# A change to a kernel

A Trainium2 kernel in raw Bass. Each change is traced through the code before it is run; then its result is given, and at the end why.

## The inputs

From the reference program:

~~~python
kernel_name = 'mk_hybrid_d1_jaxref_r8_7b8462'
~~~

The reference program's inputs, by name, type and shape:

~~~text
L0_attn_a_x: float32 [2, 1024, 128]
L0_attn_a_Wq: float32 [128, 1024]
L0_attn_a_Wkv: float32 [128, 128]
L0_attn_a_Wout: float32 [1024, 128]
L0_attn_a_bout: float32 [128]
L0_attn_a_rel_emb: float32 [32, 16]
L0_attn_b_qkv_w: float32 [128, 384]
L0_attn_b_qkv_b: float32 [384]
L0_attn_b_w1_write: float32 [128, 64]
L0_attn_b_w2_write: float32 [128, 64]
L0_attn_b_w1_read: float32 [128, 64]
L0_attn_b_w2_read: float32 [128, 64]
L0_attn_b_kv_geo_w: float32 [128, 256]
L0_attn_b_out_w: float32 [128, 128]
L0_attn_b_out_b: float32 [128]
L0_attn_b_kv_gate: float32 []
L0_attn_b_mem_scale: float32 [16]
L0_attn_b_decay_logits: float32 [16]
L0_ffn_router_w: float32 [128, 8]
L0_ffn_w1: float32 [8, 128, 512]
L0_ffn_b1: float32 [8, 512]
L0_ffn_w2: float32 [8, 512, 128]
L0_ffn_b2: float32 [8, 128]
~~~

## The kernel

This version passes the check below. Parts that the changes do not touch are left out, as marked.

~~~python
import numpy as np
import concourse.bass as bass
from concourse import mybir
from contextlib import ExitStack
F32 = mybir.dt.float32
F32R = mybir.dt.float32r
BF16 = mybir.dt.bfloat16
I32 = mybir.dt.int32
ALU = mybir.AluOpType
ACT = mybir.ActivationFunctionType
AX = mybir.AxisListType
P = 128
BATCH, SEQ, D = 2, 1024, 128
TOK = BATCH * SEQ
TILES = TOK // P
QT = SEQ // P
BANK = 512
BLK = BANK // P
# ... lines 19 to 22 left out
BIAS_W = 2 * P
BIAS_M = P + BIAS_W - 1
B_HEADS, B_DH = 16, 8
GRP = 4
REP = P // (GRP * B_DH)
PAIRS = 21
ROWS = 7 * B_HEADS
# ... lines 30 to 35 stand in the diff
    def __call__(self, ins):
        self.n += 1
        ins.then_inc(self.sem, 1)
        self.eng.wait_ge(self.sem, self.n)
class Phase:
# ... lines 41 to 45 left out
    def sem(self, name):
        sem = self.ctx.enter_context(self.nc.semaphore(f"{self.name}_{name}"))
        self.used.append(sem)
        return sem
    def psum(self, name, shape):
        return self.ctx.enter_context(self.nc.psum_tensor(f"{self.name}_{name}", shape, F32))
    def sb(self, name, shape, dt=F32):
        return self.ctx.enter_context(self.nc.sbuf_tensor(f"{self.name}_{name}", shape, dt))
# ... lines 54 to 57 left out
        for sem in self.used:
            self.nc.sync.sem_clear(sem)
        return out
def layernorm(nc, name, X, xn, xnT, ident, router=None, logit=None, beside=None):
    with Phase(nc, name) as ph:
        stats, mv = ph.sb("stats", [P, TILES, 6]), ph.sb("mv", [P, TILES, 2])
        var, dev, rstd = ph.sb("var", [P, TILES]), ph.sb("dev", [P, TILES]), ph.sb("rstd", [P, TILES])
        bank = [ph.psum(f"bank{i}", [P, BANK]) for i in range(TILES // BLK)]
        chain, var_ready, dev_ready = ph.sem("chain"), ph.sem("var_ready"), ph.sem("dev_ready")
        xn_ready, turned, copied = ph.sem("xn_ready"), ph.sem("turned"), ph.sem("copied")
        block = ph.block()
# ... lines 69 to 71 left out
        def _(dve):
            link = Chain(dve, chain)
            nc.vector.memset(xnT[:, :, 0:1], 0.0)
            for i in range(TILES):
                ins = nc.vector.bn_stats(stats[:, i, :], X[:, i, :])
            link(ins)
            for i in range(TILES):
                ins = nc.vector.bn_aggr(mv[:, i, :], stats[:, i, :])
            link(ins)
            nc.vector.tensor_scalar(var[:, :], mv[:, :, 1], EPS, None, ALU.add).then_inc(var_ready, 1)
# ... lines 82 to 88 stand in the diff
            act.wait_ge(var_ready, 1)
            nc.scalar.activation(dev[:, :], var[:, :], ACT.Sqrt).then_inc(dev_ready, 1)
            for g in range(TILES // BLK):
                act.wait_ge(turned, g + 1)
                b, at = g // (QT // BLK), 1 + (g % (QT // BLK)) * BANK
                nc.scalar.activation(xnT[:, b, at:at + BANK], bank[g][:, :], ACT.Copy).then_inc(copied, 1)
        @block.tensor
        def _(pe):
# ... lines 97 to 103 stand in the diff
                if i % BLK == 0:
                    pe.wait_ge(copied, i // BLK + 1)
                at = 1 + (i % QT) * P
                nc.tensor.matmul(logit[:, i, :], xnT[:, i // QT, at:at + P], router[:, :], start=True, stop=True)
def attention_a(nc, name, xnT, wq, KH, KL, Vd, bias_near, woa, X, ident, loaded, biased, copies, beside):
# ... lines 109 to 112 left out
    RING, SLOTS_S = 3, 3
# ... lines 114 to 147 left out
    slot, kinds = {}, []
# ... lines 149 to 152 left out
    with Phase(nc, name) as ph:
        score = [ph.psum(f"score{i}", [P, 2 * BANK]) for i in range(2)]
        bank = [ph.psum(f"slot{i}", [P, BANK]) for i in range(SLOTS_S)]
# ... lines 156 to 170 left out
        block = ph.block()
# ... lines 172 to 185 left out
        def _(pe):
# ... lines 187 to 215 left out
            def turn(g, i, half):
                dst = open_slot(slot["ab"[half], (g, i)])
                if i == 0:
                    pe.wait_ge(exp_done, (g + 1) * HS)
                for jj in range(BLK):
                    ins = nc.tensor.transpose(dst[:, jj * P:(jj + 1) * P], probs(g)[:, 2 * jj + half, i * P:(i + 1) * P], ident[:, :])
                ins.then_inc(slot_filled, 1)
# ... lines 223 to 271 left out
        def _(dve):
# ... lines 273 to 307 left out
            def add(g):
# ... lines 309 to 409 left out
def attention_b(nc, name, QS4, KS4, V9, O_all, ident, hmask, ones_r, ident_bf, later_bf, cols):
# ... lines 411 to 414 left out
    PER = len(S_STEPS)
# ... lines 416 to 419 left out
    RING, SLOTS_S = 4, 3
# ... lines 421 to 443 left out
    slot = {}
# ... lines 445 to 452 left out
    with Phase(nc, name) as ph:
        st = ph.psum("st", [P, GRP, BANK])
        bank = [ph.psum(f"slot{i}", [P, BANK]) for i in range(SLOTS_S)]
# ... lines 456 to 469 left out
        block = ph.block()
# ... lines 471 to 482 left out
        def _(pe):
# ... lines 484 to 501 left out
            def scores_t(n, pair):
# ... lines 503 to 509 left out
                for a in (2 * pair, 2 * pair + 1):
                    rows = slice(a * 32, (a + 1) * 32)
                    nc.tensor.matmul(st[:, a, lo:], KS4[rows, g, k0:k0 + P], QS4[rows, g, q0:q0 + BANK - lo], start=True, stop=False)
            def shifts_t(n, pair):
# ... lines 514 to 517 left out
                for a in (2 * pair, 2 * pair + 1):
                    rows = slice(a * 32, (a + 1) * 32)
# ... lines 520 to 535 left out
            def turn(u, blocks):
                dst = open_slot(u)
                for j in range(HALF):
                    ins = nc.tensor.transpose(dst[:, j * P:(j + 1) * P], blocks[:, j, :], ident[:, :])
                ins.then_inc(slot_filled, 1)
# ... lines 541 to 621 left out
        def _(act):
# ... lines 623 to 629 left out
            for n in range(0, STEPS + 1):
# ... lines 631 to 633 left out
                if n >= 1 and ends_chunk(n - 1):
                    i = chunks_before[n - 1]
                    act.wait_ge(pv_done, n)
                    if i >= 2:
                        act.wait_ge(slot_filled, slot["out", chunk_ends[i - 2]] + 1)
                    nc.scalar.activation(OT[i % 2][:, :], pv[:, :], ACT.Copy).then_inc(out_ready, 1)
        @block.gpsimd
        def _(pool):
            def query_alone(j):
                b, g = j // QT // NG, j // QT % NG
                at = b * SEQ + j % QT * P
                if j >= RING:
                    last = max(m for m in range((j - RING) // QT * PER, ((j - RING) // QT + 1) * PER) if tile_of(m) == j - RING)
                    pool.wait_ge(slot_filled, slot["s", last, GRP - 1] + 1)
                nc.gpsimd.tensor_tensor(alone[j % RING][:, :, :], QS4[:, g, at:at + P].bitcast(F32).unsqueeze(1).to_broadcast([P, GRP, P]),
                                        hmask.unsqueeze(2).to_broadcast([P, GRP, P]), ALU.mult).then_inc(q_alone, 1)
# ... lines 650 to 662 left out
def project_out(nc, name, O_all, blocks, w_out, bias, X, ident):
    with Phase(nc, name) as ph:
        pt = [ph.psum(f"pt{i}", [P, BANK]) for i in range(4)]
        y_ps = [ph.psum(f"y{i}", [P, BANK]) for i in range(2)]
        oT = [ph.sb(f"oT{i}", [P, blocks, P]) for i in range(2)]
        turned, y_done, y_used = ph.sem("turned"), ph.sem("y_done"), ph.sem("y_used")
        moved_act, biased = ph.sem("moved_act"), ph.sem("biased")
        block = ph.block()
# ... lines 671 to 674 left out
        def _(pe):
            def turn(i):
                for c in range(per):
                    n = i * per + c
                    if n >= 4:
                        pe.wait_ge(moved_act, n - 3)
                    for j in part(c):
                        ins = nc.tensor.transpose(pt[n % 4][:, (j % BLK) * P:(j % BLK + 1) * P],
                                                  O_all[:, i, j * P:(j + 1) * P], ident[:, :])
                    ins.then_inc(turned, 1)
            turn(0)
            for i in range(TILES):
# ... lines 687 to 694 left out
                ins.then_inc(y_done, 1)
        @block.scalar
        def _(act):
            for i in range(TILES):
                if i >= 2:
                    act.wait_ge(y_done, i - 1)
                for c in range(per):
                    act.wait_ge(turned, i * per + c + 1)
                    w = P * len(part(c))
                    nc.scalar.activation(oT[i % 2][:, c * BLK:c * BLK + len(part(c)), :].rearrange("p j q -> p (j q)"),
                                         pt[(i * per + c) % 4][:, 0:w], ACT.Copy).then_inc(moved_act, 1)
        @block.vector
        def _(dve):
            nc.vector.tensor_tensor(X[:, :, :], X[:, :, :], bias[:, :].unsqueeze(1).to_broadcast([P, TILES, D]),
                                    ALU.add).then_inc(biased, 1)
            dve.wait_ge(biased, 1)
            for i in range(TILES):
                dve.wait_ge(y_done, i + 1)
                nc.vector.tensor_tensor(X[:, i, :], X[:, i, :], y_ps[i % 2][:, 0:D], ALU.add).then_inc(y_used, 1)
def prepare_a(nc, xnT, wkv, KH, KL, Vd, beside):
    with Phase(nc, "prep_a") as ph:
# ... lines 716 to 718 left out
        block = ph.block()
        beside(block)
        @block.tensor
        def _(pe):
            for g in range(4):
                b, at = g // 2, 1 + (g % 2) * BANK
                nc.tensor.matmul(kp[g][:, :], wkv[:, 0, :], xnT[:, b, at:at + BANK],
                                 start=True, stop=True).then_inc(k_done, 1)
            for i in range(TILES):
                at = 1 + (i % QT) * P
                ins = nc.tensor.matmul(vp[i // BLK][:, (i % BLK) * P:(i % BLK + 1) * P],
                                       xnT[:, i // QT, at:at + P], wkv[:, 1, :], start=True, stop=True)
                if i % BLK == BLK - 1:
                    ins.then_inc(v_done, 1)
        @block.scalar
        def _(act):
            for g in range(4):
                act.wait_ge(k_done, g + 1)
                nc.scalar.activation(KH[:, g * BANK:(g + 1) * BANK], kp[g][:, :], ACT.Copy).then_inc(high, 1)
            for g in range(4):
                act.wait_ge(v_done, g + 1)
                nc.scalar.activation(Vd[:, g * BLK:(g + 1) * BLK, :].rearrange("p t d -> p (t d)"), vp[g][:, :], ACT.Copy)
        @block.vector
        def _(dve):
            for g in range(4):
# ... lines 744 to 750 stand in the diff
        a, ex, mask = ph.sb("a", [P, TILES, E]), ph.sb("ex", [P, TILES, E]), ph.sb("mask", [P, TILES, E])
        mask_bf = ph.sb("mask_bf", [P, TILES, E], BF16)
        tot, run, one = ph.sb("tot", [P, TILES, E]), ph.sb("run", [P, TILES, E]), ph.sb("one", [P, TILES])
        m1, m2, pos = ph.sb("m1", [P, TILES]), ph.sb("m2", [P, TILES]), ph.sb("pos", [P, TILES])
        keep, row = ph.sb("keep", [P, TILES]), ph.sb("row", [P, TILES])
        chain, shifted, exped = ph.sem("chain"), ph.sem("shifted"), ph.sem("exped")
        masked, counted = ph.sem("masked"), ph.sem("counted")
        block = ph.block()
# ... lines 759 to 761 left out
        def _(pe):
            pe.wait_ge(masked, 1)
            flat = mask_bf[:, :, :].rearrange("p t e -> p (t e)")
            nc.tensor.matmul(count[:, :, :].rearrange("p t e -> p (t e)"), upper[:, :], flat, start=True, stop=True)
            nc.tensor.matmul(total[:, :, :].rearrange("p t e -> p (t e)"), ones_bf[:, :], flat,
                             start=True, stop=True).then_inc(counted, 1)
        @block.scalar
        def _(act):
            act.wait_ge(shifted, 1)
            nc.scalar.activation(ex[:, :, :], a[:, :, :], ACT.Exp).then_inc(exped, 1)
        @block.vector
# ... lines 773 to 778 stand in the diff
            link(nc.vector.tensor_reduce(m2[:, :], ex[:, :, :], AX.X, ALU.add))
            link(nc.vector.tensor_reduce(m1[:, :], ex[:, :, :], AX.X, ALU.max))
            link(nc.vector.reciprocal(keep[:, :], m2[:, :]))
            link(nc.vector.tensor_tensor(gate[:, :], m1[:, :], keep[:, :], ALU.mult))
# ... lines 783 to 796 left out
            link(nc.vector.tensor_tensor(a[:, :, :], mask[:, :, :], ebase[:, :, :], ALU.mult))
            link(nc.vector.tensor_reduce(row[:, :], a[:, :, :], AX.X, ALU.add))
            link(nc.vector.tensor_scalar(keep[:, :], pos[:, :], float(CAP), None, ALU.is_le))
            link(nc.vector.tensor_tensor(row[:, :], row[:, :], pos[:, :], ALU.add))
            link(nc.vector.tensor_tensor(row[:, :], row[:, :], spare[:, :], ALU.subtract))
# ... lines 802 to 963 stand in the diff
    WT = 2 * QT
    with Phase(nc, "geo") as ph:
        G = ph.sb("G", [P, BATCH, 2, QT, 2, 4, H])
        T1, T2 = ph.sb("T1", [P, BATCH, WT, 6, H]), ph.sb("T2", [P, BATCH, WT, 6, H])
        L = ph.sb("L", [P, BATCH, WT, 9, H])
# ... lines 969 to 974 left out
        bank = [ph.psum(f"bank{i}", [P, BANK]) for i in range(7)]
# ... lines 976 to 978 left out
        turned, used, scored = ph.sem("turned"), ph.sem("used"), ph.sem("scored")
        nz, ez, dec_exp = ph.sem("nz"), ph.sem("ez"), ph.sem("dec_exp")
        decay_b = row_decay[0:ROWS, 0:1].to_broadcast([ROWS, BANK])
        block = ph.block()
        LINE = ((0, 1), (0, 2), (0, 3), (2, 3), (1, 3), (1, 2))
        order = [(b, g, w, c) for b in range(BATCH) for g in range(3) for w in range(2) for c in range(2)]
        PER = len(order) // BATCH
        @block.gpsimd
        def _(pool):
            constants()
        @block.tensor
        def _(pe):
# ... lines 991 to 1007 left out
            for n, (b, g, w, c) in enumerate(order):
# ... lines 1009 to 1018 left out
                ins.then_inc(turned, 1)
# ... lines 1020 to 1024 left out
        def _(act):
            nc.scalar.activation(dec_e[0:ROWS, :], decay_logits[0:ROWS, :], ACT.Exp, scale=-1.0).then_inc(dec_exp, 1)
            for i in range(TILES // 2):
                act.wait_ge(g_done, i + 1)
                b, t = i // (QT // 2), 2 * (i % (QT // 2))
                nc.scalar.activation(G[:, b, :, t:t + 2, :, :, :].rearrange("p w t a c h -> p t w (a c h)"),
                                     bank[i % 7][:, :].rearrange("p (t w k) -> p t w k", t=2, w=2), ACT.Copy).then_inc(g_moved, 1)
            for b in range(BATCH):
                act.wait_ge(lines, b + 1)
                nc.scalar.activation(T1[:, b, :, :, :].rearrange("p n c h -> p n (c h)"),
                                     L[:, b, :, 0:6, :].rearrange("p n c h -> p n (c h)"), ACT.Square).then_inc(squared, 1)
            for b in range(BATCH):
                act.wait_ge(nz, b + 1)
                nc.scalar.activation(e1[:, b * QT:(b + 1) * QT, :], z[:, b * QT:(b + 1) * QT, :], ACT.Exp, scale=-1.0).then_inc(ez, 1)
        @block.vector
        def _(dve):
# ... lines 1041 to 1053 left out
            def products(b):
# ... lines 1055 to 1062 left out
                for w in range(2):
                    rows, o = slice(w * QT, (w + 1) * QT), 3 * w
# ... lines 1065 to 1067 left out
                for w in range(2):
                    rows, o, n = slice(w * QT, (w + 1) * QT), 3 * w, 0
# ... lines 1070 to 1076 left out
            def scan(b, g):
                n = (b * 3 + g) * 4
                m = M[g % 2]
                for c in range(2):
                    dve.wait_ge(turned, n + c + 1)
# ... lines 1082 to 1091 left out
            def weigh(b):
                dve.wait_ge(scored, b + 1)
                rows = slice(b * QT, (b + 1) * QT)
                nc.vector.tensor_tensor(z[:, rows, :], s_ps[:, rows, :], scale_row[:, :].unsqueeze(1).to_broadcast([P, QT, H]),
                                        ALU.mult).then_inc(nz, 1)
            def gates(b):
                rows = slice(b * QT, (b + 1) * QT)
# ... lines 1099 to 1120 left out
def prepare_b(nc, xnT, w_kv, kv_bias, w_q, q_bias, gate, QS4, KS4, V9, hi_sign, lo_q, lo_k, ident):
    H = B_HEADS
    NG = H // GRP
    with Phase(nc, "prep_b") as ph:
# ... lines 1125 to 1135 left out
        block = ph.block()
# ... lines 1137 to 1162 left out
        def _(act):
            def high_keys(i):
                act.wait_ge(k_done, i + 1)
                nc.scalar.activation(KS4[:, :, i * P:(i + 1) * P], k_ps[i % 2][:, :].rearrange("p (g t) -> p g t", g=NG),
                                     ACT.Copy, scale=hi_sign[:, 1:2]).then_inc(k_high, 1)
            act.wait_ge(shifted, 1)
            for i in range(TILES):
# ... lines 1170 to 1176 left out
                nc.scalar.activation(QS4[:, g, t * BANK:(t + 1) * BANK], q[i % 4][:, :], ACT.Copy, scale=hi_sign[:, 0:1]).then_inc(q_high, 1)
# ... lines 1178 to 1182 left out
        def _(dve):
            nc.vector.tensor_scalar(q_shift[:, :], q_bias[:, :], -(B_DH ** -0.5), None, ALU.mult).then_inc(shifted, 1)
            def repeat(i):
# ... lines 1186 to 1188 left out
                nc.vector.tensor_copy(rep[i % 2][:, :, :, :, :].rearrange("p g a r d -> p (g a) r d"),
                                      kv[:, i, 0, :, :].unsqueeze(2).to_broadcast([P, H, REP, B_DH])).then_inc(rep_done, 1)
            def low(i):
# ... lines 1192 to 1194 left out
                nc.vector.scalar_tensor_tensor(dst, q[i % 4][:, :], lo_q, dst.bitcast(F32), ALU.mult, ALU.add).then_inc(q_low, 1)
                dve.wait_ge(k_high, i + 1)
                dst = KS4[:, :, i * P:(i + 1) * P]
                nc.vector.scalar_tensor_tensor(dst, k_ps[i % 2][:, :].rearrange("p (g t) -> p g t", g=NG), lo_k,
                                               dst.bitcast(F32), ALU.mult, ALU.add).then_inc(k_free, 1)
            for i in range(TILES):
                dve.wait_ge(kv_done, i + 1)
                nc.vector.tensor_tensor(kv[:, i, :, :, :].rearrange("p a h d -> p (a h d)"), kv_ps[i % 2][:, :],
                                        kv_bias[:, :], ALU.add).then_inc(kv_read, 1)
# ... lines 1204 to 1211 left out
        def _(pool):
            link = Chain(pool, pool_chain)
            nc.gpsimd.memset(V9[:, :, :, B_DH:], 1.0)
            for i in range(TILES):
                pool.wait_ge(kv_read, i + 1)
                for a in range(2):
                    geo = kv[:, i, 2 + a, :, :]
                    ins = nc.gpsimd.tensor_tensor(geo, geo, gate[:, i, :].unsqueeze(2).to_broadcast([P, H, B_DH]), ALU.mult)
                link(ins)
                nc.gpsimd.tensor_tensor(kv[:, i, 0, :, :], kv[:, i, 0, :, :], kv[:, i, 2, :, :], ALU.add).then_inc(keyed, 1)
                nc.gpsimd.tensor_tensor(V9[:, i, :, 0:B_DH], kv[:, i, 1, :, :], kv[:, i, 3, :, :], ALU.add)
# ... lines 1223 to 1228 left out
def tables():
# ... lines 1230 to 1238 left out
    put("prio", np.tile(E - np.arange(E), (P, TILES)))
    put("ebase", np.tile(CAP * np.arange(E), (P, TILES)))
# ... lines 1241 to 1248 left out
    copy = (r // B_DH) % REP
# ... lines 1250 to 1266 left out
    return t
def build(nc, t, out):
    ctx = ExitStack()
    with ctx:
        def sb(name, shape, dt=F32):
# ... lines 1272 to 1278 stand in the diff
        upper_bf, ones_bf = sb("upper_bf", [P, P], BF16), sb("ones_bf", [P, P], BF16)
        wkv = sb("wkv", [P, 2, 2, A_DH])
        woa, bouta = sb("woa", [P, A_HEADS * A_DH // P, D]), sb("bouta", [P, D])
        router, b1T = sb("router", [P, E]), sb("b1T", [P, FB, E])
        w_geo, qkvw, geow = sb("w_geo", [P, 4, 4 * B_HEADS]), sb("qkvw", [P, 3 * D]), sb("geow", [P, 2 * D])
        w_kv, w_q = sb("w_kv", [P, BANK]), sb("w_q", [P, B_HEADS // GRP, P])
        kv_bias, q_bias = sb("kv_bias", [P, BANK]), sb("q_bias", [P, B_HEADS // GRP])
        wob, boutb = sb("wob", [P, 1, D]), sb("boutb", [P, D])
# ... lines 1287 to 1293 stand in the diff
        KH, KL = (attn.enter_context(nc.sbuf_tensor(n, [P, TOK], F32R)) for n in ("KH", "KL"))
        Vd = attn.enter_context(nc.sbuf_tensor("Vd", [P, TILES, P], F32))
        wqa = attn.enter_context(nc.sbuf_tensor("wqa", [P, A_HEADS * A_DH], F32))
        bias_near = attn.enter_context(nc.sbuf_tensor("bias_near", [P, A_HEADS, BANK], F32))
        ph = attn.enter_context(Phase(nc, "setup"))
# ... lines 1299 to 1301 left out
        g_stored, zfill, late, small = (ph.sem(n) for n in ("g_stored", "zfill", "late", "small"))
        tables_ready, biased, cleared = ph.sem("tables_ready"), ph.sem("biased"), ph.sem("cleared")
        expanded = [ph.sem(f"expanded{i}") for i in range(2)]
        first = ExitStack()
        LATE = 10 + 4
        g_ps = first.enter_context(nc.psum_tensor("g", [P, BANK], F32))
        block = first.enter_context(nc.Block())
        @block.sync
        def _(sp):
            sp.dma_start(X[:, :, :], t["x"].rearrange("b (t p) d -> p (b t) d", p=P)).then_inc(loaded, 16)
            sp.dma_start(tab[:, :], t["table"]).then_inc(loaded, 16)
            sp.dma_start(rel[0:BUCKETS, :], t["rel_emb"]).then_inc(loaded, 16)
            for i in range(2):
                sp.dma_start(wkv[:, i, :, :], bass.AP(tensor=t["Wkv"].tensor, offset=i * A_DH, ap=[[2 * A_DH, P], [0, 2], [1, A_DH]])
                             ).then_inc(loaded, 16)
            sp.wait_ge(loaded, 16 * 5)
        @block.tensor
        def _(pe):
            pe.wait_ge(loaded, 16 * 5)
            pe.wait_ge(zeroed, 1)
            lo, hi = COLS["bucket"]
            nc.tensor.matmul(g_ps[0:A_HEADS, 0:BIAS_M], rel[:, :], tab[0:BUCKETS + 1, lo:hi], start=True, stop=True).then_inc(g_done, 1)
        @block.vector
        def _(dve):
# ... lines 1326 to 1331 stand in the diff
            nc.vector.tensor_copy(ones_bf[:, :], col["ones"])
        first.close()
        def fills(block):
            @block.sync
            def _(sp):
                sp.wait_ge(g_ready, 1)
                sp.dma_start(by_dist_dram[:, :], g_sb[:, :]).then_inc(g_stored, 16)
                sp.wait_ge(g_stored, 16)
                sp.dma_start(wqa[:, :], t["Wq"]).then_inc(tables_ready, 16)
                for i in range(2):
                    heads = slice(i * A_HEADS // 2, (i + 1) * A_HEADS // 2)
                    sp.dma_start(bias_dram[:, :].rearrange("(h p) w -> h p w", p=P)[heads],
                                 bass.AP(tensor=by_dist_dram, offset=heads.start * BIAS_M + P - 1,
                                         ap=[[BIAS_M, A_HEADS // 2], [-1, P], [1, BIAS_W]])).then_inc(expanded[i], 16)
        def bias_stored(block):
            @block.sync
            def _(sp):
                for i in range(2):
                    heads = slice(i * A_HEADS // 2, (i + 1) * A_HEADS // 2)
                    sp.wait_ge(expanded[i], 16)
                    sp.dma_start(bias_near[:, heads, BANK - BIAS_W:], bias_dram[:, :].rearrange("(h p) w -> p h w", p=P)[:, heads, :]).then_inc(tables_ready, 16)
# ... lines 1353 to 1359 left out
                ):
                    sp.dma_start(dst, src).then_inc(late, 16)
        def last_loads(block):
            @block.sync
            def _(sp):
                for h in range(ROWS // B_HEADS):
                    sp.dma_start(decay[h * B_HEADS:(h + 1) * B_HEADS, :], t["decay_logits"].rearrange("(h a) -> h a", a=1)).then_inc(small, 16)
                for a in range(GRP):
                    for r in range(REP):
                        sp.dma_start(q_bias[a * 32 + r * B_DH:a * 32 + (r + 1) * B_DH, :],
                                      bass.AP(tensor=t["qkv_b"].tensor, offset=a * B_DH, ap=[[1, B_DH], [GRP * B_DH, B_HEADS // GRP]]), allow_slow_non_contiguous=True
                                      ).then_inc(small, 16)
# ... lines 1372 to 1384 stand in the diff
            nc.gpsimd.tensor_copy(w_kv[:, 0:2 * D], qkvw[:, D:]).then_inc(cleared, 1)
            nc.gpsimd.tensor_copy(w_kv[:, 2 * D:], geow[:, :]).then_inc(cleared, 1)
            nc.gpsimd.tensor_copy(w_q[:, :, :].rearrange("p g (a r d) -> p (g a) r d", a=GRP, r=REP),
                                  qkvw[:, 0:D].rearrange("p (h d) -> p h d", h=B_HEADS).unsqueeze(2).to_broadcast([P, B_HEADS, REP, B_DH])).then_inc(cleared, 1)
            pool.wait_ge(cleared, 4)
            w_lines = geow[:, :].rearrange("p (w a c h) -> p w a c h", w=2, a=2, c=4)
            for i in range(4):
                nc.gpsimd.tensor_copy(w_lines[:, i % 2, i // 2, :, :].rearrange("p c h -> p h c"),
                                      w_geo[:, i, :].rearrange("p (h c) -> p h c", c=4)).then_inc(cleared, 1)
            pool.wait_ge(cleared, 8)
# ... lines 1395 to 1411 stand in the diff
            ones_r = a.enter_context(nc.sbuf_tensor("ones_r", [P, P], F32R))
            ident_bf, later_bf = (a.enter_context(nc.sbuf_tensor(n, [P, P], BF16)) for n in ("ident_bf", "later_bf"))
            cols = [a.enter_context(nc.sbuf_tensor(f"cols{i}", [P, QT, P], F32)) for i in range(2)]
            def constants():
                nc.gpsimd.tensor_copy(ones_r[:, :], col["ones"])
# ... lines 1417 to 1422 left out
            QS4, KS4 = (a.enter_context(nc.sbuf_tensor(n, [P, B_HEADS // GRP, TOK], F32R)) for n in ("QS4", "KS4"))
            V9 = a.enter_context(nc.sbuf_tensor("V9", [P, TILES, B_HEADS, 32], F32))
            O = a.enter_context(nc.sbuf_tensor("Ob", [P, TILES, D], F32))
            lo = COLS["low"][0]
            prepare_b(nc, xnT, w_kv, kv_bias, w_q, q_bias, gate_b, QS4, KS4, V9, col["sign"],
# ... lines 1428 to 1434 stand in the diff
            @block.sync
            def _(sp):
                sp.dma_start(out.rearrange("b (t p) d -> p (b t) d", p=P), X[:, :, :]).then_inc(stored, 16)
                sp.wait_ge(stored, 16)
def kernel(**inputs):
# ... lines 1440 to 1455 left out
~~~

## The check

Each version is built for the chip and then run in the instruction-level simulator with its race detector on. The run must end, and the outputs must be finite and agree with the reference within bounds. A version can fail by a data race, a semaphore race, a deadlock, NaN or inf, wrong values, a read of memory that it has not written, or a refusal by the build. The simulator fills memory that was never written with NaN and refuses most reads of bytes that still belong to an earlier tile. The race detector takes semaphore waits and drains, with what follows from them, as order. Queue order serves between TensorE's matmuls and transposes, except in the row-tile case below; on another engine it does not order a compute instruction's write after an earlier compute instruction's read, whatever the distance. It also counts as data races, when nothing orders them, two engines on one PSUM bank and 32-partition quadrant, reads included; two matmuls from different row tiles of one tiling mode into one bank and quadrant; and two Pool instructions in which different Q7 cores both read or both write the same 16 partitions, the cores being counted from each operand's start partition. A wait on an engine's compute instruction covers its earlier compute instructions. Most reads of SBUF or PSUM bytes last written under another tensor's name are refused, padding included.

## Change 1, to the kernel above

~~~diff
--- before.py
+++ after.py
@@ -30,6 +30,7 @@
 E, F, CAP = 8, 512, TOK // 8
 FB = F // P
 SLOTS = E * CAP
+DW = D + 4
 class Chain:
     def __init__(self, eng, sem):
         self.eng, self.sem, self.n = eng, sem, 0
@@ -82,7 +83,7 @@
             dve.wait_ge(dev_ready, 1)
             link(nc.vector.reciprocal(rstd[:, :], dev[:, :]))
             for i in range(TILES):
-                nc.vector.tensor_scalar(xn[:, i, :], X[:, i, :], mv[:, i, 0:1], rstd[:, i:i + 1],
+                nc.vector.tensor_scalar(xn[:, i, 0:D], X[:, i, :], mv[:, i, 0:1], rstd[:, i:i + 1],
                                         ALU.subtract, ALU.mult).then_inc(xn_ready, 1)
         @block.scalar
         def _(act):
@@ -97,7 +98,7 @@
             for i in range(TILES):
                 pe.wait_ge(xn_ready, i + 1)
                 j = i % BLK
-                ins = nc.tensor.transpose(bank[i // BLK][:, j * P:(j + 1) * P], xn[:, i, :], ident[:, :])
+                ins = nc.tensor.transpose(bank[i // BLK][:, j * P:(j + 1) * P], xn[:, i, 0:D], ident[:, :])
                 if j == BLK - 1:
                     ins.then_inc(turned, 1)
             for i in range(TILES if router is not None else 0):
@@ -744,7 +745,7 @@
                 dve.wait_ge(high, g + 1)
                 nc.vector.tensor_tensor(KL[:, g * BANK:(g + 1) * BANK], kp[g][:, :],
                                         KH[:, g * BANK:(g + 1) * BANK].bitcast(F32), ALU.subtract)
-def route(nc, name, logit, consts, slot, gate):
+def route(nc, name, logit, consts, slot, gate, token):
     upper, ones_bf, prio, ebase, spare = consts
     with Phase(nc, name) as ph:
         count, total = (ph.psum(n, [P, BANK // E, E])[:, 0:TILES, :] for n in ("count", "total"))
@@ -773,6 +774,7 @@
         def _(dve):
             link = Chain(dve, chain)
             nc.vector.memset(one[:, :], 1.0)
+            nc.vector.tensor_scalar(token, spare[:, :], -(SLOTS + 1.0), None, ALU.add)
             link(nc.vector.tensor_reduce(m1[:, :], logit[:, :, :], AX.X, ALU.max))
             nc.vector.tensor_tensor(a[:, :, :], logit[:, :, :], wide(m1), ALU.subtract).then_inc(shifted, 1)
             dve.wait_ge(exped, 1)
@@ -802,162 +804,128 @@
             link(nc.vector.tensor_tensor(row[:, :], row[:, :], keep[:, :], ALU.mult))
             link(nc.vector.tensor_tensor(row[:, :], row[:, :], spare[:, :], ALU.add))
             nc.vector.tensor_scalar(slot[:, :], row[:, :], -1.0, None, ALU.add)
-def experts(nc, name, xn, X, slot, gate, b1T, b2_dram, w1_dram, w2_dram, xe_dram, ye_dram, ident):
+def experts(nc, name, xn, X, slot, gate, b1T, w1, w2, b2, weights, xe_dram, ye_dram, ident):
     with Phase(nc, name) as ph:
-        NW = 2
-        w1 = [ph.sb(f"w1_{i}", [P, F]) for i in range(NW)]
-        w2 = [ph.sb(f"w2_{i}", [P, FB, D]) for i in range(NW)]
-        b2 = [ph.sb(f"b2_{i}", [P, D]) for i in range(NW)]
-        xe = [ph.sb(f"xe{i}", [P, 2, D]) for i in range(NW)]
-        xeT = [ph.sb(f"xeT{i}", [P, CAP]) for i in range(NW)]
-        hT = [ph.sb(f"hT{i}", [P, FB, CAP]) for i in range(NW)]
-        ye = [ph.sb(f"ye{i}", [P, 2, D]) for i in range(NW)]
+        RING = 2
+        xe = ph.sb("xe", [P, SLOTS // P, DW])
+        xeT = [ph.sb(f"xeT{i}", [P, CAP]) for i in range(RING)]
+        hT = [ph.sb(f"hT{i}", [P, FB, CAP]) for i in range(RING)]
+        ye = [ph.sb(f"ye{i}", [P, 2, D]) for i in range(RING)]
         back = ph.sb("back", [P, TILES, D])
-        t_ps = [ph.psum(f"t{i}", [P, BANK])[:, 0:CAP] for i in range(2)]
-        h_ps = [ph.psum(f"h{i}", [P, 2, CAP]) for i in range(4)]
-        y_ps = [ph.psum(f"y{i}", [P, BLK, D])[:, 0:2, :] for i in range(2)]
-        sent = ph.sem("sent")
-        w1_ready, w2_ready = [ph.sem(f"w1_ready{i}") for i in range(NW)], [ph.sem(f"w2_ready{i}") for i in range(NW)]
-        xe_ready = [ph.sem(f"xe_ready{i}") for i in range(NW)]
-        turned, xeT_ready, h_done = ph.sem("turned"), ph.sem("xeT_ready"), ph.sem("h_done")
+        t_ps = [ph.psum(f"t{i}", [P, BANK])[:, 0:CAP] for i in range(RING)]
+        h_ps = [ph.psum(f"h{i}", [P, 2, CAP]) for i in range(2 * RING)]
+        y_ps = [ph.psum(f"y{i}", [P, BLK, D])[:, 0:2, :] for i in range(RING)]
+        sent, turned, xeT_ready, h_done = ph.sem("sent"), ph.sem("turned"), ph.sem("xeT_ready"), ph.sem("h_done")
         relu_act, relu_dve, y_done, ye_ready = ph.sem("relu_act"), ph.sem("relu_dve"), ph.sem("y_done"), ph.sem("ye_ready")
-        stored = [ph.sem(f"stored{i}") for i in range(NW)]
+        xe_ready = [ph.sem(f"xe_ready{e}") for e in range(E)]
+        returned = [ph.sem(f"returned{i}") for i in range(RING)]
         fetched = [ph.sem(f"fetched{i}") for i in range(TILES // BLK)]
         block = ph.block()
-        ITS = E // NW
-        def first_layer(eng, e, i):
-            eng.dma_start(w1[i][:, :], bass.AP(tensor=w1_dram.tensor, offset=e * (D * F), ap=[[F, P], [1, F]])).then_inc(w1_ready[i], 16)
         @block.gpsimd
         def _(pool):
             for i in range(TILES):
                 pool.indirect_dma_start(out=xe_dram[:, :], out_offset=bass.IndirectOffsetOnAxis(ap=slot[:, i:i + 1], axis=0),
                                         in_=xn[:, i, :], in_offset=None).then_inc(sent, 16)
-            def rows(e, i):
-                pool.dma_start(xe[i][:, :, :], bass.AP(tensor=xe_dram, offset=e * (CAP * D),
-                                                       ap=[[D, P], [P * D, 2], [1, D]])).then_inc(xe_ready[i], 16)
-            pool.wait_ge(sent, 16 * TILES)
-            for i in range(NW):
-                rows(i, i)
-            with pool.Fori(0, ITS - 1) as it:
-                for i in range(NW):
-                    pool.wait_ge(turned, it * NW + i + 1)
-                    rows((it + 1) * NW + i, i)
-            for i in range(NW):
-                pool.wait_ge(stored[i], 16 * (ITS + 1))
-            for i in range(TILES):
-                pool.indirect_dma_start(out=back[:, i, :], out_offset=None, in_=ye_dram[:, :],
-                                        in_offset=bass.IndirectOffsetOnAxis(ap=slot[:, i:i + 1], axis=0)).then_inc(fetched[i // BLK], 16)
+            for e in range(E):
+                pool.wait_ge(ye_ready, e + 1)
+                for c in range(2):
+                    token = xe[:, 2 * e + c, D:D + 1].bitcast(I32)
+                    pool.indirect_dma_start(out=ye_dram[:, :], out_offset=bass.IndirectOffsetOnAxis(ap=token, axis=0),
+                                            in_=ye[e % RING][:, c, :], in_offset=None).then_inc(returned[e % RING], 16)
         @block.sync
         def _(sp):
-            def second_layer(e, i):
-                sp.dma_start(w2[i][:, :, :], bass.AP(tensor=w2_dram.tensor, offset=e * (F * D),
-                                                     ap=[[D, P], [P * D, FB], [1, D]])).then_inc(w2_ready[i], 16)
-                sp.dma_start(b2[i][:, :], bass.AP(tensor=b2_dram.tensor, offset=e * D, ap=[[0, P], [1, D]])).then_inc(w2_ready[i], 16)
-            for i in range(NW):
-                first_layer(sp, i, i)
-                second_layer(i, i)
-            def body(it, last):
-                for i in range(NW):
-                    n = it * NW + i
-                    if not last:
-                        sp.wait_ge(ye_ready, n + 2)
-                        second_layer((it + 1) * NW + i, i)
-                    sp.wait_ge(ye_ready, n + 2)
-                    sp.dma_start(bass.AP(tensor=ye_dram, offset=n * (CAP * D),
-                                         ap=[[D, P], [P * D, 2], [1, D]]), ye[i][:, :, :]).then_inc(stored[i], 16)
-            with sp.Fori(0, ITS - 1) as it:
-                body(it, False)
-            body(ITS - 1, True)
+            sp.wait_ge(sent, 16 * TILES)
+            for e in range(E):
+                sp.dma_start(xe[:, 2 * e:2 * e + 2, :], bass.AP(tensor=xe_dram, offset=e * (CAP * DW),
+                                                                ap=[[DW, P], [P * DW, 2], [1, DW]])).then_inc(xe_ready[e], 16)
+            for i in range(RING):
+                sp.wait_ge(returned[i], 32 * (E // RING))
+            for i in range(TILES // BLK):
+                sp.dma_start(back[:, i * BLK:(i + 1) * BLK, :], bass.AP(tensor=ye_dram, offset=i * (BLK * P * D),
+                                                                       ap=[[D, P], [P * D, BLK], [1, D]])).then_inc(fetched[i], 16)
         @block.tensor
         def _(pe):
-            for sem in (xeT_ready, ye_ready):
-                pe.sem_inc(sem, 1)
-            for sem in (relu_act, relu_dve):
-                pe.sem_inc(sem, 2)
-            for sem in stored:
-                pe.sem_inc(sem, 16)
-            def turn(it, i):
-                n = it * NW + i
-                pe.wait_ge(xe_ready[i], (it + 1) * 16)
-                if not (isinstance(it, int) and it == 0):
-                    pe.wait_ge(xeT_ready, n)
+            def turn(e):
+                pe.wait_ge(xe_ready[e], 16)
+                if e >= RING:
+                    pe.wait_ge(xeT_ready, e - RING + 1)
                 for c in range(2):
-                    ins = nc.tensor.transpose(t_ps[i][:, c * P:(c + 1) * P], xe[i][:, c, :], ident[:, :])
+                    ins = nc.tensor.transpose(t_ps[e % RING][:, c * P:(c + 1) * P], xe[:, 2 * e + c, 0:D], ident[:, :])
                 ins.then_inc(turned, 1)
-            def first(it, i):
-                n = it * NW + i
-                pe.wait_ge(xeT_ready, n + 2)
-                pe.wait_ge(w1_ready[i], (it + 1) * 16)
-                pe.wait_ge(relu_act, n + 1)
-                pe.wait_ge(relu_dve, n + 1)
+            def first(e):
+                pe.wait_ge(xeT_ready, e + 1)
+                pe.wait_ge(weights[e], 48)
+                if e >= RING:
+                    pe.wait_ge(relu_act, e - RING + 1)
+                    pe.wait_ge(relu_dve, e - RING + 1)
                 for f in range(FB):
-                    ins = nc.tensor.matmul(h_ps[2 * i + f // 2][:, f % 2, :], w1[i][:, f * P:(f + 1) * P], xeT[i][:, :],
+                    ins = nc.tensor.matmul(h_ps[2 * (e % RING) + f // 2][:, f % 2, :], w1[:, e, f * P:(f + 1) * P], xeT[e % RING][:, :],
                                            start=True, stop=True)
                     if f % 2:
                         ins.then_inc(h_done, 1)
-            def second(it, i):
-                n = it * NW + i
-                pe.wait_ge(relu_act, n + 3)
-                pe.wait_ge(relu_dve, n + 3)
-                pe.wait_ge(w2_ready[i], (it + 1) * 32)
-                pe.wait_ge(ye_ready, n + 1)
+            def second(e):
+                pe.wait_ge(relu_act, e + 1)
+                pe.wait_ge(relu_dve, e + 1)
+                if e >= RING:
+                    pe.wait_ge(ye_ready, e - RING + 1)
                 for c in range(2):
                     for f in range(FB):
-                        ins = nc.tensor.matmul(y_ps[i][:, c, :], hT[i][:, f, c * P:(c + 1) * P], w2[i][:, f, :],
+                        ins = nc.tensor.matmul(y_ps[e % RING][:, c, :], hT[e % RING][:, f, c * P:(c + 1) * P], w2[:, e, f, :],
                                                start=f == 0, stop=f == FB - 1)
                 ins.then_inc(y_done, 1)
-            assert NW == 2
-            turn(0, 0)
-            turn(0, 1)
-            first(0, 0)
-            with pe.Fori(0, ITS - 1) as it:
-                first(it, 1)
-                turn(it + 1, 0)
-                second(it, 0)
-                first(it + 1, 0)
-                turn(it + 1, 1)
-                second(it, 1)
-            first(ITS - 1, 1)
-            second(ITS - 1, 0)
-            second(ITS - 1, 1)
+            turn(0)
+            turn(1)
+            first(0)
+            for e in range(E):
+                if e + 1 < E:
+                    first(e + 1)
+                if e + 2 < E:
+                    turn(e + 2)
+                second(e)
         @block.scalar
         def _(act):
-            def body(it, last):
-                for i in range(NW):
-                    n = it * NW + i
-                    act.wait_ge(turned, n + 1)
-                    nc.scalar.activation(xeT[i][:, :], t_ps[i][:, :], ACT.Copy).then_inc(xeT_ready, 1)
-                    act.wait_ge(h_done, 2 * n + 1)
-                    for f in range(2):
-                        ins = nc.scalar.activation(hT[i][:, f, :], h_ps[2 * (i % 2)][:, f, :], ACT.Relu,
-                                                   bias=b1T[:, f, bass.ds(n, 1)])
-                    ins.then_inc(relu_act, 1)
-                    if not last:
-                        act.wait_ge(h_done, 2 * n + 2)
-                        first_layer(act, (it + 1) * NW + i, i)
-            with act.Fori(0, ITS - 1) as it:
-                body(it, False)
-            body(ITS - 1, True)
+            def copy(e):
+                act.wait_ge(turned, e + 1)
+                if e >= RING:
+                    act.wait_ge(h_done, 2 * (e - RING) + 2)
+                nc.scalar.activation(xeT[e % RING][:, :], t_ps[e % RING][:, :], ACT.Copy).then_inc(xeT_ready, 1)
+            def relu(e):
+                act.wait_ge(h_done, 2 * e + 1)
+                if e >= RING:
+                    act.wait_ge(y_done, e - RING + 1)
+                for f in range(2):
+                    ins = nc.scalar.activation(hT[e % RING][:, f, :], h_ps[2 * (e % RING)][:, f, :], ACT.Relu, bias=b1T[:, f, e:e + 1])
+                ins.then_inc(relu_act, 1)
+            copy(0)
+            copy(1)
+            relu(0)
+            for e in range(E):
+                if e + 1 < E:
+                    relu(e + 1)
+                if e + 2 < E:
+                    copy(e + 2)
         @block.vector
         def _(dve):
-            def body(it):
-                for i in range(NW):
-                    n = it * NW + i
-                    dve.wait_ge(h_done, 2 * n + 2)
-                    for f in range(2, FB):
-                        ins = nc.vector.tensor_scalar(hT[i][:, f, :], h_ps[2 * (i % 2) + 1][:, f % 2, :],
-                                                      b1T[:, f, bass.ds(n, 1)], 0.0, ALU.add, ALU.max)
-                    ins.then_inc(relu_dve, 1)
-                    dve.wait_ge(w2_ready[i], (it + 1) * 32)
-                    dve.wait_ge(y_done, n + 1)
-                    dve.wait_ge(stored[i], (it + 1) * 16)
-                    nc.vector.tensor_tensor(ye[i][:, :, :], y_ps[i][:, :, :],
-                                            b2[i][:, :].unsqueeze(1).to_broadcast([P, 2, D]), ALU.add).then_inc(ye_ready, 1)
-            with dve.Fori(0, ITS) as it:
-                body(it)
+            def relu(e):
+                dve.wait_ge(h_done, 2 * e + 2)
+                if e >= RING:
+                    dve.wait_ge(y_done, e - RING + 1)
+                for f in range(2, FB):
+                    ins = nc.vector.tensor_scalar(hT[e % RING][:, f, :], h_ps[2 * (e % RING) + 1][:, f % 2, :],
+                                                  b1T[:, f, e:e + 1], 0.0, ALU.add, ALU.max)
+                ins.then_inc(relu_dve, 1)
+            relu(0)
+            for e in range(E):
+                if e + 1 < E:
+                    relu(e + 1)
+                dve.wait_ge(y_done, e + 1)
+                if e >= RING:
+                    dve.wait_ge(returned[e % RING], 32 * (e // RING))
+                nc.vector.tensor_tensor(ye[e % RING][:, :, :], y_ps[e % RING][:, :, :],
+                                        b2[:, e, :].unsqueeze(1).to_broadcast([P, 2, D]), ALU.add).then_inc(ye_ready, 1)
             for i in range(TILES):
                 if i % BLK == 0:
-                    dve.wait_ge(fetched[i // BLK], 16 * BLK)
+                    dve.wait_ge(fetched[i // BLK], 16)
                 nc.vector.scalar_tensor_tensor(X[:, i, :], back[:, i, :], gate[:, i:i + 1], X[:, i, :], ALU.mult, ALU.add)
 def geometry(nc, xnT, w_geo, sel, decay_logits, scale_row, kv_gate, gate, ident, constants):
     H = B_HEADS
@@ -1272,7 +1240,7 @@
             return ctx.enter_context(nc.sbuf_tensor(name, shape, dt))
         def dram(name, shape):
             return nc.dram_tensor(name, shape, F32, kind="Internal")
-        X, xn, xnT = sb("X", [P, TILES, D]), sb("xn", [P, TILES, D]), sb("xnT", [P, BATCH, SEQ + 1])
+        X, xn, xnT = sb("X", [P, TILES, D]), sb("xn", [P, TILES, DW]), sb("xnT", [P, BATCH, SEQ + 1])
         tab = sb("tab", [P, TABLE_W])
         col = {k: tab[:, lo:hi] for k, (lo, hi) in COLS.items()}
         ident = col["ident"]
@@ -1287,7 +1255,8 @@
         kv_gate, scale_row, decay = sb("kv_gate", [P, 1]), sb("scale_row", [P, B_HEADS]), sb("decay", [P, 1])
         slot, gate = sb("slot", [P, TILES], I32), sb("gate", [P, TILES])
         bias_dram = dram("bias_by_query_and_key", [A_HEADS * P, BIAS_W])
-        by_dist_dram, xe_dram, ye_dram = dram("bias_by_distance", [B_HEADS, BIAS_M]), dram("to_experts", [SLOTS + TOK, D]), dram("from_experts", [SLOTS + TOK, D])
+        by_dist_dram = dram("bias_by_distance", [B_HEADS, BIAS_M])
+        xe_dram, ye_dram = ([dram(f"{n}{k}", [SLOTS + TOK, w]) for k in range(2)] for n, w in (("to_experts", DW), ("from_experts", D)))
         def row(a, n, offset=0):
             return bass.AP(tensor=a.tensor, offset=offset, ap=[[0, P], [1, n]])
         attn = ExitStack()
@@ -1326,6 +1295,8 @@
             nc.vector.memset(rel[BUCKETS:BUCKETS + 1, :], 1.0).then_inc(zeroed, 1)
             nc.vector.memset(bias_near[:, :, 0:BANK - BIAS_W], 0.0)
             nc.vector.memset(kv_bias[:, 2 * D:], 0.0)
+            nc.vector.memset(xn[:, :, D + 1:], 0.0)
+            nc.vector.tensor_scalar(xn[:, :, D].bitcast(I32), col["spare"], -1.0, None, ALU.add)
             dve.wait_ge(g_done, 1)
             nc.vector.tensor_copy(g_sb[:, :], g_ps[0:A_HEADS, 0:BIAS_M]).then_inc(g_ready, 1)
             nc.vector.tensor_copy(upper_bf[:, :], col["upper"])
@@ -1372,13 +1343,14 @@
                 for f in range(FB):
                     sp.dma_start(b1T[:, f, :], t["b1"][:, f * P:(f + 1) * P].rearrange("e p -> p e"), allow_slow_non_contiguous=True).then_inc(small, 16)
                 sp.wait_ge(cleared, 1)
-                sp.dma_start(bass.AP(tensor=xe_dram, offset=0, ap=[[D, P], [P * D, TILES], [1, D]]), xn[:, :, :]).then_inc(zfill, 16)
-                sp.dma_start(bass.AP(tensor=ye_dram, offset=SLOTS * D, ap=[[D, P], [P * D, TILES], [1, D]]), xn[:, :, :]).then_inc(zfill, 16)
-                sp.wait_ge(zfill, 32)
+                for k in range(2):
+                    sp.dma_start(bass.AP(tensor=xe_dram[k], offset=0, ap=[[DW, P], [P * DW, TILES], [1, DW]]), xn[:, :, :]).then_inc(zfill, 16)
+                    sp.dma_start(bass.AP(tensor=ye_dram[k], offset=0, ap=[[D, P], [P * D, TILES], [1, D]]), xn[:, :, 0:D]).then_inc(zfill, 16)
+                sp.wait_ge(zfill, 64)
                 sp.wait_ge(late, 16 * LATE)
                 sp.wait_ge(small, 16 * (ROWS // B_HEADS + GRP * REP + FB))
         def copies(pool):
-            nc.gpsimd.memset(xn[:, :, :], 0.0).then_inc(cleared, 1)
+            nc.gpsimd.memset(xn[:, :, 0:D], 0.0).then_inc(cleared, 1)
             pool.wait_ge(late, 16 * LATE)
             nc.gpsimd.tensor_tensor(X[:, :, :], X[:, :, :], bouta[:, :].unsqueeze(1).to_broadcast([P, TILES, D]),
                                     ALU.add).then_inc(biased, 1)
@@ -1395,17 +1367,27 @@
             pool.wait_ge(biased, 1)
         layernorm(nc, "a_ln", X, xn, xnT, ident, beside=fills)
         prepare_a(nc, xnT, wkv[:, :, :, :].rearrange("p a b d -> p a (b d)"), KH, KL, Vd, bias_stored)
-        def moe(name):
-            with nc.psum_tensor(name + "_logit", [P, BANK // E, E], F32) as banked:
-                logit = banked[:, 0:TILES, :]
-                layernorm(nc, name + "_ln", X, xn, xnT, ident, router, logit)
-                route(nc, name + "_route", logit,
-                      (upper_bf, ones_bf) + tuple(col[k].rearrange("p (t e) -> p t e", t=TILES) for k in ("prio", "ebase"))
-                      + (col["spare"],), slot, gate)
-            experts(nc, name + "_experts", xn, X, slot, gate, b1T, t["b2"], t["w1"], t["w2"], xe_dram, ye_dram, ident)
+        def moe(name, k):
+            with Phase(nc, name + "_weights") as w:
+                w1, w2, b2 = w.sb("w1", [P, E, F]), w.sb("w2", [P, E, FB, D]), w.sb("b2", [P, E, D])
+                weights = [w.sem(f"expert{e}") for e in range(E)]
+                def loads(block):
+                    @block.sync
+                    def _(sp):
+                        for e in range(E):
+                            sp.dma_start(w1[:, e, :], t["w1"][e]).then_inc(weights[e], 16)
+                            sp.dma_start(w2[:, e, :, :], t["w2"][e].rearrange("(f p) d -> p f d", p=P)).then_inc(weights[e], 16)
+                            sp.dma_start(b2[:, e, :], row(t["b2"], D, e * D)).then_inc(weights[e], 16)
+                with nc.psum_tensor(name + "_logit", [P, BANK // E, E], F32) as banked:
+                    logit = banked[:, 0:TILES, :]
+                    layernorm(nc, name + "_ln", X, xn, xnT, ident, router, logit, loads)
+                    route(nc, name + "_route", logit,
+                          (upper_bf, ones_bf) + tuple(col[k].rearrange("p (t e) -> p t e", t=TILES) for k in ("prio", "ebase"))
+                          + (col["spare"],), slot, gate, xn[:, :, D].bitcast(I32))
+                experts(nc, name + "_experts", xn, X, slot, gate, b1T, w1, w2, b2, weights, xe_dram[k], ye_dram[k], ident)
         with attn:
             attention_a(nc, "attn_a", xnT, wqa, KH, KL, Vd, bias_near, woa, X, ident, (tables_ready, 16 * 3), biased, copies, last_loads)
-        moe("moe1")
+        moe("moe1", 0)
         layernorm(nc, "b_ln", X, xn, xnT, ident)
         with ExitStack() as a:
             gate_b = a.enter_context(nc.sbuf_tensor("gate_b", [P, TILES, B_HEADS], F32))
@@ -1428,7 +1410,7 @@
                       tab[:, lo:lo + 1], tab[:, lo + 1:lo + 2], ident)
             attention_b(nc, "attn_b", QS4, KS4, V9, O, ident, col["hmask"], ones_r, ident_bf, later_bf, cols)
             project_out(nc, "out_b", O, 1, wob, boutb, X, ident)
-        moe("moe2")
+        moe("moe2", 1)
         with Phase(nc, "store") as ph:
             stored = ph.sem("stored")
             block = ph.block()
~~~

### Trace

1. Hunks in order.
 - `DW = D + 4` = 132 is added.
 - `layernorm` writes and transposes `xn[:, i, 0:D]`.
 - `route` gains `token`, written from `spare` on the Vector queue.
 - `experts` is rewritten. Weights come in as `w1, w2, b2, weights`, `xe` becomes one [P, 16, 132] buffer, Fori loops are unrolled, and there are per-expert `xe_ready`, a `returned` pair and `fetched`. Results are scattered by token index, and `back` is a plain load.
 - `xn` becomes [P, TILES, DW]. `xe_dram` and `ye_dram` become pairs.
 - The setup Vector block gains a memset of `xn[:, :, D + 1:]` and a `tensor_scalar` from `col["spare"]` into `xn[:, :, D]`.
 - `last_loads` fills both pairs, with `zfill` at 64. `copies` clears only `0:D`.
 - `moe` gets `k`, a weights Phase and `loads`. The calls pass 0 and 1.

2. Layernorm widths. X is [P, 16, 128] and `xn[:, i, 0:D]` is 128 wide; the transpose takes the same 128 columns. Column 128 (the index) is untouched by layernorm. The shapes agree.

3. Token values in `route`. `slot` is `row - 1`, and for a dropped token `row` becomes `spare`. If spare = SLOTS + 1 + token, a dropped token goes to row SLOTS + token, and `token = spare - (SLOTS + 1)` is its index. The table line for `spare` is left out, but the old use of `spare` rows in [SLOTS, SLOTS + TOK) supports this form. SLOTS = 8 * 256 = 2048. The write goes to int32 in SBUF, as `slot` does, and is legal. Its first reader is the scatter in the next Phase.

4. Scatter uniqueness in `ye_dram`. An occupied slot carries its token index, 0..2047, once. An unoccupied slot r keeps the fill's `spare - 1` = 2048 + r, a distinct row below 4096. No index repeats within a DMA, which the Trainium skill's DMA page requires. Dropped tokens read rows 0..2047, zeroed by the fill. The second layer has its own pair, so no stale token rows remain. This depends on column D holding `spare - 1` when the fill runs.

5. Fill order. `copies` memsets `0:D` and increments `cleared`; `last_loads` waits for 1, then issues four DMAs of 16 each, and 64 covers them. Columns 129..131 come from the setup memset and column 128 from the setup `tensor_scalar`, both in a block closed earlier by `first.close()`. All 132 columns have a writer.

6. Experts, Pool and SP queues. Sends: 16 DMAs, `sent` = 256, and SP waits for `16 * TILES` = 256. Each `xe_ready[e]` reaches 16, and PE waits for 16. Does Pool read the index column before the load lands? It waits `ye_ready >= e + 1`, which follows y_done, the second matmul, the transposes and finally `xe_ready[e]`; closed by `pe.wait_ge(xe_ready[e], 16)`.

7. `returned` by hand. e=0 gives `returned[0]` = 32. DVE at e=2 waits for 32 before rewriting `ye[0]`; at e=6 it waits for 96 after e=0,2,4. The next increment needs that write, so the full count has one meaning. The last value is 4 * 32 = 128, and SP waits for `32 * (E // RING)` = 128. `fetched[i]` is 16 and DVE waits for 16.

8. PE, ACT and DVE rings. PE: turn 0, turn 1, first 0, then first 1, turn 2, second 0. Turn 2 needs xeT_ready 1, given by copy 0. ACT: copy 0, copy 1, relu 0, relu 1, copy 2. Copy 2 waits h_done 2, given by first 0. First 2 needs relu_act 1 and relu_dve 1, available. ACT relu 2 waits y_done 1, after second 0, which needs relu 0 only. At e=7, second 7 needs relu_act 8. No cycle. `h_ps` reuse at e=2 waits on both relu counters. `y_ps` reuse waits ye_ready e-1. Banks: 2 + 4 + 2 = 8, with no logit tensor still open.

9. Weights. Each expert's semaphore gets three increments of 16, and PE waits for 48; b2 on DVE follows through y_done. The load goes into `w` buffers that outlive layernorm and route. Size: 16 + 16 + 4 KiB per partition, opened outside the attention buffers. The generator's own `k` does not rebind `moe`'s `k`.

10. Setup Vector block, new lines. The old lines 1326 to 1331 are exactly six: the `rel` memset, the `bias_near` memset, the `kv_bias` memset, `dve.wait_ge(g_done, 1)`, the `g_sb` copy and the `upper_bf` copy. Nothing precedes the `rel` memset in this function. The new `nc.vector.tensor_scalar(xn[:, :, D].bitcast(I32), col["spare"], -1.0, None, ALU.add)` stands before `dve.wait_ge(g_done, 1)`. What does it read? `col` is a view of `tab`, which is filled in the same block by `sp.dma_start(tab[:, :], t["table"]).then_inc(loaded, 16)`. Who orders that DMA before the read? SP waits `16 * 5` on its own queue and PE waits `16 * 5` before its matmul. DVE would inherit that only through g_done, and it has not yet waited. The old reads of the table, `col["upper"]` and `col["ones"]`, come after that wait.

11. Does any earlier boundary supply the order? The DMA is issued inside this same block, so its entry cannot cover it. The memsets before the read wait for nothing. DVE reads the `spare` columns of `tab` while the DMA may still be writing: two accesses with no semaphore between them. Timing makes it worse: X (1 MiB) goes first, and DVE has only some short memsets ahead. The bytes may well be NaN fill, and the converted indices would be garbage, spoiling step 4's premise. Still, the unordered pair exists on every schedule.

12. Weighing. Routing, rings, counts and scatter hold from the printed lines. The setup read of `col["spare"]` ahead of `g_done` is an unordered read against the table's DMA write, in the kernel's first block, so it is met before anything else. Garbage indices or an unwritten read would be the same fault by another name; the race report is the likeliest first form. The forecast is a data race on `tab`.

Verdict before the run: it fails with a data race (chance of passing: 4 in 100).

### Result

The version read memory that it had not written, or went out of bounds.

~~~text
RuntimeError: Attempt to read data for sbuf tensor tab (id: 9) accessed memory that's uninitialized
~~~

## Trying a fix

Steps 10 and 11 found it: the uninitialized `tab` in the message is what `col["spare"]` views, read before `dve.wait_ge(g_done, 1)`. The read must follow that wait, since the matmul behind `g_done` starts only after PE's `loaded` wait of `16 * 5`; no new semaphore is needed.

~~~diff
--- before.py
+++ after.py
@@ -1297,6 +1297,6 @@
             nc.vector.memset(kv_bias[:, 2 * D:], 0.0)
             nc.vector.memset(xn[:, :, D + 1:], 0.0)
+            dve.wait_ge(g_done, 1)
             nc.vector.tensor_scalar(xn[:, :, D].bitcast(I32), col["spare"], -1.0, None, ALU.add)
-            dve.wait_ge(g_done, 1)
             nc.vector.tensor_copy(g_sb[:, :], g_ps[0:A_HEADS, 0:BIAS_M]).then_inc(g_ready, 1)
             nc.vector.tensor_copy(upper_bf[:, :], col["upper"])
~~~

The read of `tab` now follows all five loads through PE's wait and `g_done`. The write of column `D` stays in the block that `first.close()` ends, well before the fills read it. No count changes, no wait is added and the moved instruction carries no increment, so no cycle can arise. What remains is a second fault hidden until now: the rewritten `experts` or its index scatter. Those counts recount correctly, so a pass is likely. Chance of passing: 85 in 100.

The patched version passed the check.

The pass confirms that moving the one line was enough, and that the rewritten `experts` and the buffers `w1`, `w2` and `b2` hid no second fault from the check; it was not run on a chip. The patch cures the fault with a wait that already stood there. The index conversion now stands between that wait and the `g_sb` copy.

## Why change 1 failed

The deciding rule is twofold: the check refuses unwritten bytes, and the Trainium skill's DMA page says data has landed only once the full increment has arrived. Before the change, the printed Vector reads of the table in this block, `col["upper"]` and `col["ones"]`, both followed `g_done`.

A chip has no such refusal. It could take stale bytes as row numbers for the empty slots and scatter expert rows to arbitrary places (not run).

The trace in hindsight. Steps 10 and 11 reached the right line, pair and missing wait, and the patched version's pass bears them out. Step 12 chose the wrong form: "the race report is the likeliest first form". It assumed without checking that the detector reports an unordered pair before the memory check looks at the bytes.

The evidence was already on the page. Step 11 noted that X goes first, that the memsets are short, and that the bytes "may well be NaN fill". The printed lines fill `tab` once, by the second DMA, so an early reader finds bytes no one has written. That favoured a refused read over a race report.

The counts in steps 6 to 9 stand on recount, and the patched version's run showed no second fault.

To carry over. When an added instruction reads a DMA-filled table in the block that loads it, check that it stands after a wait implying the load's full count. If the reader reaches a once-written buffer before its only write, expect an unwritten read rather than a race report.
